# A change to a kernel

A Trainium2 kernel in raw Bass. Each change is traced through the code before it is run; then its result is given, and at the end why.

## The inputs

From the reference program:

~~~python
kernel_name = 'mk_audio_tower_d1_tok_audfeat768_r4_b19ad9'
~~~

The reference program's inputs, by name, type and shape:

~~~text
x: float32 [32, 125, 192]
L0_tok_w: float32 [192, 1]
L0_tok_b: float32 [1]
L0_attn_w_qkv: float32 [576, 192]
L0_attn_b_qkv: float32 [576]
L0_attn_w_proj: float32 [192, 192]
L0_attn_b_proj: float32 [192]
L0_attn_sw_qkv: float32 [576]
L0_attn_sw_proj: float32 [192]
L0_attn_s_a1: float32 [1]
L0_attn_s_attn: float32 [1]
L0_attn_s_a2: float32 [1]
L0_attn_s_a3: float32 [1]
L0_ffn_scale: float32 [192]
L0_ffn_gate_w: float32 [16, 192]
L0_ffn_gate_b: float32 [16]
L0_ffn_w1: float32 [16, 192, 384]
L0_ffn_b1: float32 [16, 384]
L0_ffn_w2: float32 [16, 192, 192]
L0_ffn_b2: float32 [16, 192]
~~~

## The kernel

This version passes the check below. Parts that the changes do not touch are left out, as marked.

~~~python
from contextlib import ExitStack
import numpy as np
import concourse.bass as bass
from concourse import mybir
ALU = mybir.AluOpType
ACT = mybir.ActivationFunctionType
AX = mybir.AxisListType.X
F32 = mybir.dt.float32
F16 = mybir.dt.float16
BF16 = mybir.dt.bfloat16
I8 = mybir.dt.int8
I16 = mybir.dt.int16
I32 = mybir.dt.int32
U16 = mybir.dt.uint16
B, N, C = 32, 125, 192
# ... lines 16 to 26 left out
STEP = 256
TOPK = 4
REGION = T
NBLK = E * REGION // STEP
ROWS = 128 * NT
FILL = 1024
NFILL = -(-(NBLK + 1) * STEP // FILL)
NS = T * TOPK // STEP + E - 1
UNROLL = 8
HEAD = 16
HEADQ = NQ - 2
assert (HEADQ * 4 * KEEP * TOPK - E * (STEP - 1)) // STEP >= HEAD
ROW = 2 * C + 16
OUTSIDE = 65536
XS = 16.0
WS = 64.0
# ... lines 43 to 50 left out
def audio_tower(nc, x, tok_w, tok_b, w_qkv, b_qkv, w_proj, b_proj, sw_qkv, sw_proj, s_a1, s_attn,
                s_a2, s_a3, ffn_scale, gate_w, gate_b, w1, b1, w2, b2, out):
    ctx = ExitStack()
    with ctx:
# ... lines 55 to 61 left out
        region = nc.dram_tensor("region", (NFILL * FILL // STEP, STEP, ROW), I16, kind="Internal").ap()
        region_rows = region.rearrange("k p c -> (k p) c")
        y_dram = nc.dram_tensor("expert_rows", (ROWS * TOPK, C), F32, kind="Internal").ap()
# ... lines 65 to 96 left out
        w2s = sb("w2s", [128, 4, E, C], F16)
# ... lines 98 to 153 left out
        nat_words = w2s[0:MAIN, 1, :, :].rearrange("p e c -> p (e c)").bitcast(F32)
        i8_words = w2s[0:MAIN, 3, E - 4:E, :].rearrange("p e c -> p (e c)").bitcast(I8)
# ... lines 156 to 167 left out
        meta = [carve([2, 16], I16, 2) for _ in range(UNROLL)]
        xTa = [carve([3 * STEP], I16, 2) for _ in range(4)]
        lin = [carve([2, STEP], F32, 4) for _ in range(2)]
        gsig = [carve([2, STEP], F32, 4) for _ in range(2)]
        act_f = [carve([2, STEP], F32, 4) for _ in range(2)]
        act_f += [buf[:, :, :].rearrange("p a b -> p (a b)").bitcast(F32)[:, 0:2 * STEP].rearrange("p (k n) -> p k n", k=2)
# ... lines 174 to 179 left out
        ysb = [flat[0][:, 1536 + 384 * i:1536 + 384 * i + 384].rearrange("p (j c) -> p j c", j=2) for i in range(4)]
        ybuf = [w1s[:, i // 4, 4 * (i % 4):4 * (i % 4) + 4, :].rearrange("p e f -> p (e f)").bitcast(F32) for i in range(16)]
        ybuf += [w2s[:, i // 2, 8 * (i % 2):8 * (i % 2) + 8, :].rearrange("p e f -> p (e f)").bitcast(F32) for i in range(8)]
        xTb = [buf[:, :, :].rearrange("p a b -> p (a b)").bitcast(I16)[:, 0:3 * STEP].rearrange("p (k n) -> p k n", k=3)
# ... lines 184 to 187 left out
        avE = [sb(f"avE{i}", [128, STEP], F16) for i in range(4)]
        tEb = [sb(f"tEb{i}", [128, STEP], F16) for i in range(4)]
# ... lines 190 to 228 left out
        pS = pb("pS", [128, 4, 512], F32)
        pP = pb("pP", [128, 2, 1024], BF16)
        pO = pb("pO", [128, 512], F32)
        pX = pb("pX", [128, 512], F32)
        proj_ps = pP[:, 1, 512:896].bitcast(F32)
        s_all = pS[:, :, 0:HC * KEEP]
        u_all = S_u[:, :, :].rearrange("p (j c) m -> p j (c m)", j=4)
        xsel_ps = [pS[:, 2 * i:2 * i + 2, :].rearrange("p b (t c) -> p (b t) c", t=2)[:, 0:3, 0:C] for i in range(2)]
        bc_ps = [pO[:, 0:4 * N].rearrange("p (b n) -> p b n", b=4), pX[:, 0:4 * N].rearrange("p (b n) -> p b n", b=4)]
        wT_ps = [pP[:, i, :].bitcast(F16) for i in range(2)]
        wpT_ps = pO[:, :].bitcast(BF16)[:, 0:HC * C].rearrange("p (c n) -> p c n", c=HC)
        xT_ps = pX[:, 0:C].bitcast(F16).rearrange("p (k n) -> p k n", k=3)
        v_ps = pX[0:MAIN, 0:2 * C].rearrange("p (b c) -> p b c", b=2)
        first_xT = [bank[:, 0:C].bitcast(F16).rearrange("p (k n) -> p k n", k=3) for bank in (pX, pS[:, 0, :], pS[:, 1, :])]
        first_ps = [pX] + [pS[:, j, :] for j in range(4)] + [pO]
        v_first = [bank[0:MAIN, 0:2 * C].rearrange("p (b c) -> p b c", b=2) for bank in (pX, pS[:, 0, :])]
        rT_ps = [pX[:, 0:C * m].bitcast(F16).rearrange("p (k n) -> p k n", k=3) for m in (2, 1)]
        expert_ps = pX[:, 0:3 * E].rearrange("p (i e) -> p i e", i=3)
        sum_ps = [pS[:, b, 0:C] for b in range(4)]
        rT_last = [pO[:, 0:C * m].bitcast(F16).rearrange("p (k n) -> p k n", k=3) for m in (2, 1)]
        expert_last = pO[:, 0:3 * E].rearrange("p (i e) -> p i e", i=3)
        cnt_ps = [pS[:, 0, 0:E], pO[:, 0:E]]
        tab_ps = [bank[:, 128:256].rearrange("p (v t) -> p v t", v=2) for bank in (pS[:, 1, :], pO)]
        hidG = [pP[:, i, :].bitcast(F32)[:, 0:STEP] for i in range(2)]
# ... lines 253 to 259 stand in the diff
            norm1 high1 low1 pool_steps xT_tail xr_filled xr_drained qk_cast bias_rows v_cast
            scores_ready u_ready max_ready w_ready g_ready rho_ready pow_ready sq_ready e_ready
            sum_ready sum1_ready ln_ready y_ready ratio_ready rb_ready p_ready pT_ready pTs_ready o_ready
            o8_ready oq_ready proj_ready pr_a resid stats2
            dve_chain root2 var2 ssq2 base_ready norm2 high2 low2 tT_drained ter_copied coeffs
            spread log_ready root_ready
# ... lines 266 to 272 stand in the diff
        meta_loaded = [sem(f"meta_loaded{i}") for i in range(UNROLL)]
        step_loaded = [sem(f"step_loaded{i}") for i in range(UNROLL)]
        y_sent = [sem(f"y_sent{i}") for i in range(4)]
        y_loaded = [sem(f"y_loaded{i}") for i in range(NQ)]
        x_loaded = [sem(f"x_loaded{i}") for i in range(4)]
        stage_loaded = [sem(f"stage_loaded{i}") for i in range(2)]
        K_UQ, K_X, K_IX, K_GB, K_C, K_NB2, K_KK, K_CO, K_TINY = range(9)
        def k(col):
            return kf[:, col:col + 1]
        def low_halves(eng, pairs, full, done):
            eng.tensor_tensor(pairs[:, :, C:256], full[:, :, CA:C], pairs[:, :, CA:C], ALU.subtract).then_inc(done, 1)
            eng.tensor_tensor(pairs[:, :, 256:384], full[:, :, 0:CA], pairs[:, :, 0:CA], ALU.subtract).then_inc(done, 1)
        LAST = NT + 6
        def quad_at(st, phase):
            q = (st - phase) // 3
            return q if (st - phase) % 3 == 0 and 0 <= q < NQ else None
        COEFFS, NORM, TURN, GATE, RANK, SEND = 5, 6, 7, 7, 8, 9
        TAILQ = NQ - 2
        def fill_order():
            order = []
            for st in range(LAST):
# ... lines 294 to 299 left out
                if quad_at(st, RANK) is not None:
                    order += [("rank", quad_at(st, RANK))]
                if quad_at(st, TURN) is not None:
# ... lines 303 to 305 left out
                if quad_at(st, GATE) is not None:
# ... lines 307 to 316 left out
        for st in range(LAST):
            if st <= NT and quad_at(st, SEND) is not None:
                queue += [(quad_at(st, SEND), n) for n in range(3 * TOPK)]
            if st > NT and quad_at(st, RANK) is not None and quad_at(st, RANK) < NQ - 1:
                queue += [(quad_at(st, RANK), n) for n in range(3 * TOPK)]
            room = 5 if st == NT else len(queue) if st > NT else (3, 3, 6)[st % 3]
            SENDS.append(queue[:room])
            del queue[:room]
        def tile_slots(eng, slot, count=NT + 3):
            for st in range(count):
                slot(st, st, st // 3)
        def turned(q):
            return rT_ps if q < NQ - 1 else rT_last
        def experts_of(q):
            return expert_ps if q < NQ - 1 else expert_last
        COLUMNS = ((0, FF, 0), (FF + CA, 2 * FF, FF), (FF, FF + CA, 2 * CA))
        def step_slots(eng, slot, between=None):
            for st in range(NS + 7):
                slot(st, st, st // UNROLL)
                if between is not None:
                    between(st)
# ... lines 338 to 343 stand in the diff
            return full.rearrange("p k (n j) -> p k j n", j=2)
        def active(st, lag):
            return lag <= st < NS + lag
        block = ctx.enter_context(nc.Block())
        @block.sync
        def _(sp):
            def small(dst, src):
                sp.dma_start(dst, src, allow_slow_non_contiguous=True).then_inc(s["small_loaded"], 16)
            sp.dma_start(wtok[:, :], tok_w.rearrange("c o -> (o c)").partition_broadcast(N)).then_inc(s["tok_loaded"], 16)
            sp.dma_start(sc[:, 0:1], tok_b.partition_broadcast(128), allow_slow_non_contiguous=True).then_inc(s["shift_loaded"], 16)
            for g in range(4):
                for lo, hi in ((0, SPREAD), (SPREAD, N)):
                    sp.dma_start(x_in[lo:hi, 8 * g:8 * g + 8, :],
                                 x[8 * g:8 * g + 8, lo:hi].rearrange("b n c -> n b c")).then_inc(x_loaded[g], 16)
            for col, v in enumerate((s_a1, s_attn, s_a2, s_a3)):
                small(sc[:, col + 1:col + 2], v.partition_broadcast(128))
            sp.dma_start(w_nat, w_qkv.rearrange("(j p) c -> p j c", p=MAIN)).then_inc(s["nat_loaded"], 16)
            sp.dma_start(wp_nat, w_proj.rearrange("(j p) c -> p j c", p=MAIN)).then_inc(s["nat_loaded"], 16)
            small(sw_n[:, 0:6], sw_qkv.rearrange("(j p) -> p j", p=MAIN))
            small(sw_n[:, 6:8], sw_proj.rearrange("(j p) -> p j", p=MAIN))
            small(vA[:, :], sw_qkv[2 * C:3 * C].partition_broadcast(128))
# ... lines 365 to 370 left out
            sp.wait_ge(s["pads_zeroed"], 2)
            for j in range(4):
                for dst, src in ((qkA, sw_qkv), (qkB, b_qkv)):
                    small(dst[32 * j:32 * j + DH, :],
                          src[0:2 * C].rearrange("(c j d) -> j d c", j=4, d=DH)[j])
            sp.wait_ge(s["extra_zero"], 1)
            gT = gate_w.rearrange("e c -> c e")
            for dst, src in ((extra[:, 0:E], gT[0:CA]), (extra[0:CB, E:2 * E], gT[CA:C]),
# ... lines 379 to 381 left out
                sp.dma_start(dst, src, allow_slow_non_contiguous=True).then_inc(s["extra_loaded"], 16)
            def load_pair(r, e):
                st, two = stage_in[r], bass.ds(e, 2)
# ... lines 385 to 387 left out
                for dst, src in loads:
                    sp.dma_start(dst, src.rearrange("e k f -> k e f")).then_inc(stage_loaded[r], 16)
                for p in (64, 96):
                    sp.dma_start(st[p:p + 1, :, 1152:1536], b1[two, :].unsqueeze(0)).then_inc(stage_loaded[r], 16)
                    sp.dma_start(st[p:p + 1, :, 1536:1728], b2[two, :].unsqueeze(0)).then_inc(stage_loaded[r], 16)
            sp.wait_ge(s["zeroed"], 8)
            def fill_rows(f):
                sp.dma_start(region_rows[FILL * f:FILL * f + FILL].rearrange("(p j) c -> p j c", p=128),
# ... lines 396 to 398 left out
            for dst in [y_rows[i, :, KEEP:MAIN] for i in range(3)] + [y_rows[2, :, MAIN + KEEP - 2 * TAIL:128]]:
                sp.dma_start(dst.rearrange("q p r c -> q (p r) c"),
# ... lines 401 to 403 left out
            sp.wait_ge(s["route_consts"], ROUTE_CONSTS)
            for m in range(2, E // 2 + 1):
                for f in range(*((0, 24) if m == 2 else (24, 34) if m == 3 else (34, NFILL) if m == 4 else (0, 0))):
                    fill_rows(f)
                if m < E // 2:
                    sp.wait_ge(s["stage_low"], 12 * (m - 1))
                    load_pair(m % 2, 2 * m)
            def sent(quads):
                for r in range(3):
                    sp.wait_ge(row_sent[r], 16 * 12 * len(range(r, quads, 3)))
            sent(HEADQ)
            sp.wait_ge(s["tabs_ready"], 1)
            for done in ("scores_ready", "g_ready", "rho_ready", "pow_ready", "sq_ready", "e_ready", "ratio_ready", "rb_ready"):
                sp.wait_ge(s[done], NT)
            def load_step(st, p, it):
                b = st % UNROLL
                if st >= NS:
                    return
                if st == HEAD:
                    sent(NQ)
                    sp.wait_ge(s["tabs_ready"], 3)
                late = int(st >= HEAD)
                _, (k,) = nc.values_load_multi_w_load_instructions(
# ... lines 427 to 433 stand in the diff
                             transpose=True).then_inc(step_loaded[b], 16)
                sp.dma_start(meta[b], region[bass.ds(k, 1), :, 2 * C:ROW].rearrange("o (p j) c -> p (o j) c", j=2),
                             allow_slow_non_contiguous=True).then_inc(meta_loaded[b], 16)
            step_slots(sp, load_step)
            for b in range(4):
                sp.wait_ge(y_sent[b], 32 * ((NS + 3 - b) // 4))
            for n in range(NT):
                sp.dma_start(ybuf[n], y_tiles[n]).then_inc(y_loaded[n // 3], 16)
            for q in range(NQ):
                sp.wait_ge(s["combined"], TOPK * 2 * (q + 1))
                sp.wait_ge(s["tile_out"], q + 1)
                row = 4 * KEEP * q
                sp.dma_start(out_rows[row:row + 3 * KEEP].rearrange("(i p) c -> p i c", p=KEEP),
                             xsel[0:KEEP, 3 * q:3 * q + 3, :]).then_inc(s["out_stored"], 16)
                row += 3 * KEEP
                sp.dma_start(out_rows[row:row + 64].rearrange("(i p) c -> p i c", p=TAIL),
                             xsel[MAIN:128, 3 * q:3 * q + 2, :]).then_inc(s["out_stored"], 16)
                sp.dma_start(out_rows[row + 64:row + KEEP],
                             xsel[MAIN:MAIN + KEEP - 64, 3 * q + 2, :]).then_inc(s["out_stored"], 16)
            sp.wait_ge(s["out_stored"], 16 * 3 * NQ)
        @block.gpsimd
        def _(pool):
# ... lines 456 to 472 left out
            def low_extra():
                pool.wait_ge(s["extra_high"], 3)
                for done, (dst, a, b) in enumerate(((gws[:, 1, :], extra[:, 0:E], gws[:, 0, :]),
# ... lines 476 to 478 left out
                    pool.tensor_tensor(dst, a, b, ALU.subtract).then_inc(s["extra_low"], 1)
            def low_pair(m, e, r, first, issued):
                st, two = stage_in[r], bass.ds(e, 2)
# ... lines 482 to 484 left out
                parts += [(slice(0, 128), 0, w2s, 768, C, 0), (slice(0, CB), 2, w2s, 960, C, 0)]
                parts += [(slice(96, 128), 3, w1s, 1152 + a, b - a, to) for a, b, to in COLUMNS]
                parts += [(slice(96, 128), 3, w2s, 1536, C, 0)]
                for done, (rows, kind, ws, at, width, to) in enumerate(parts):
# ... lines 489 to 494 left out
                    pool.tensor_tensor(ws[rows, min(kind + 1, 3), two, to:to + width], st[rows, :, at:at + width],
                                       ws[rows, kind, two, to:to + width], ALU.subtract).then_inc(s["stage_low"], 1)
# ... lines 497 to 526 left out
            for t, v in [(buf, XS) for buf in [tEr] + tEb] + [(buf, XS * WS) for buf in avE]:
# ... lines 528 to 539 left out
            def constants():
# ... lines 541 to 546 left out
                pool.tensor_scalar(one_ws[:, :], one_row[:, :], WS, None, ALU.mult)
                pool.wait_ge(s["small_loaded"], 16 * 21)
                pool.wait_ge(s["inv_ready"], 2)
                pool.tensor_scalar(qkA[:, :], qkA[:, :], inv[:, 0:1], 1.0 / XS, ALU.mult, ALU.mult)
                pool.tensor_scalar(qkB[:, :], qkB[:, :], inv[:, 0:1], None, ALU.mult)
                pool.tensor_scalar(vA[:, :], vA[:, :], inv[:, 0:1], 1.0 / XS, ALU.mult, ALU.mult)
                pool.tensor_scalar(vB[:, :], vB[:, :], inv[:, 0:1], None, ALU.mult)
                follow(pool.tensor_scalar(fs[:, :], fs[:, :], WS, None, ALU.mult))
# ... lines 555 to 582 left out
            def send_row(q, n):
# ... lines 584 to 586 left out
                pool.indirect_dma_start(region_rows, bass.IndirectOffsetOnAxis(ap=slots[q % 3][:, i, m:m + 1], axis=0),
# ... lines 588 to 595 left out
            def router_constants():
# ... lines 597 to 599 left out
                follow(pool.tensor_scalar(extra[:, 2 * E:], extra[:, 2 * E:], WS, None, ALU.mult))
# ... lines 601 to 606 left out
            def slot(st, n, q):
# ... lines 608 to 615 left out
                if quad_at(st, TURN) is not None and quad_at(st, TURN) < TAILQ:
# ... lines 617 to 643 left out
            def send_rows(st, p, it):
                b = (st - 7) % 4
                if active(st, 7):
                    pool.wait_ge(s["y_out"], p - 6)
                    pool.wait_ge(s["dest_ready"], p - 6)
                    settled()
                    for j in range(2):
                        pool.indirect_dma_start(y_dram, bass.IndirectOffsetOnAxis(ap=dest[(st - 7) % 8][:, j:j + 1], axis=0),
                                                ysb[b][:, j, :], None, bounds_check=ROWS * TOPK - 1,
# ... lines 653 to 659 left out
        def _(act):
            act.wait_ge(s["zeroed"], 8)
            act.activation(rs[:, 1, 0:1], zrow[:, 0:2].bitcast(F32), ACT.Sqrt)
            def whole_weights():
                act.wait_ge(s["inv_ready"], 2)
                act.wait_ge(s["nat_loaded"], 32)
                for j in range(6):
                    act.activation(w_i8[:, j, :], w_nat[:, j, :], ACT.Identity, scale=isw_n[:, j:j + 1]).then_inc(s["nat8"], 1)
                for j in range(2):
                    act.activation(wp_i8[:, j, :], wp_nat[:, j, :], ACT.Identity, scale=isw_n[:, 6 + j:7 + j]).then_inc(s["nat8"], 1)
            def widen_weights():
                act.wait_ge(s["nat8"], 8)
                act.activation(w_wide[:, :, 0:C], w_i8, ACT.Copy).then_inc(s["nat_wide"], 1)
                act.activation(w_wide[:, :, C:256], w_i8[:, :, CA:C], ACT.Copy).then_inc(s["nat_wide"], 1)
                for j in range(2):
                    act.activation(wp_wide[:, j, :, 0:DH], wp_i8[:, j, :].rearrange("p (h d) -> p h d", d=DH),
                                   ACT.Copy).then_inc(s["nat_wide"], 1)
            def take_weights():
                act.wait_ge(s["wt_ps"], 3)
                for dst, src in ((WA, wT_ps[0]), (WD, wT_ps[1])):
                    act.activation(dst[:, 0:768].rearrange("p (g d) -> p g d", d=32)[:, :, 0:DH],
                                   src[:, 0:2 * C].rearrange("p (g d) -> p g d", d=DH), ACT.Copy).then_inc(s["wt_done"], 1)
                    act.activation(dst[:, 768:768 + C], src[:, 2 * C:3 * C], ACT.Copy).then_inc(s["wt_done"], 1)
                act.activation(WpT[:, :, :], wpT_ps, ACT.Copy).then_inc(s["wt_done"], 1)
            def high_extra():
                act.wait_ge(s["extra_scaled"], 1)
                for dst, src in ((gws[:, 0, :], extra[:, 0:E]), (gws[:, 2, :], extra[:, E:2 * E]),
                                 (gws[64:128, 3, :], extra[64:128, 2 * E:3 * E])):
                    act.activation(dst, src, ACT.Copy).then_inc(s["extra_high"], 1)
            def scale_bias(loaded, r):
                st = stage_in[r]
                act.wait_ge(stage_loaded[r], loaded)
                act.activation(st[64:128, :, 1152:1344], st[64:128, :, 1152:1344], ACT.Copy, scale=WS)
                act.activation(st[64:128, :, 1536:1728], st[64:128, :, 1536:1728], ACT.Copy, scale=WS)
                act.activation(st[64:128, :, 1344:1536], st[64:128, :, 1344:1536], ACT.Identity, scale=WS,
                               bias=one_ws[64:128, :]).then_inc(s["bias_scaled"], 1)
                act.activation(st[:, :, 768:1152], st[:, :, 768:1152], ACT.Copy, scale=WS)
            def scale_w1(r):
                st = stage_in[r]
                for h in range(2):
                    act.activation(st[:, :, 384 * h:384 * h + 384], st[:, :, 384 * h:384 * h + 384], ACT.Identity,
                                   scale=fs[:, h:h + 1]).then_inc(s["stage_scaled"], 1)
            def high_bias(m, e, r):
                act.wait_ge(s["bias_scaled"], m + 1)
                for a, b, to in COLUMNS:
                    act.activation(w1s[64:128, 3, bass.ds(e, 2), to:to + b - a], stage_in[r][64:128, :, 1152 + a:1152 + b],
                                   ACT.Copy).then_inc(s["stage_high"], 1)
                act.activation(w2s[64:128, 3, bass.ds(e, 2), :], stage_in[r][64:128, :, 1536:1728],
                               ACT.Copy).then_inc(s["stage_high"], 1)
                act.wait_ge(s["stage_scaled"], m * 2 + 2)
                act.activation(w2s[:, 0:4:2, bass.ds(e, 2), :].rearrange("p k e f -> p e k f"),
                               stage_in[r][:, :, 768:1152].rearrange("p e (k f) -> p e k f", k=2),
                               ACT.Copy).then_inc(s["stage_high"], 1)
            def high_w1(e, r):
                for a, b, to in COLUMNS:
                    act.activation(w1s[:, 0:4:2, bass.ds(e, 2), to:to + b - a].rearrange("p k e f -> p e k f"),
                                   stage_in[r][:, :, 0:768].rearrange("p e (k f) -> p e k f", k=2)[:, :, :, a:b],
                                   ACT.Copy).then_inc(s["stage_high"], 1)
            def high_x(q):
                act.wait_ge(s["norm1"], 3 * q + 3)
                act.activation(xw[:, :, 0:C], xn[:, :, :], ACT.Copy).then_inc(s["high1"], 1)
            def quant_qk(q, c, at, bank=pX):
# ... lines 722 to 724 left out
                act.activation(qk8[:, c, :], bank[:, 0:384], ACT.Identity, scale=qkA[:, c:c + 1],
                               bias=qkB[:, c:c + 1]).then_inc(s["xr_drained"], 1)
            def quant_scores(n):
# ... lines 728 to 730 left out
                act.activation(u_all, s_all, ACT.Identity, scale=k(K_UQ)).then_inc(s["u_ready"], 1)
            def high_rows(q):
# ... lines 733 to 735 left out
                act.activation(rows[q % 3][:, :, 0:C], tn[:, :, :], ACT.Copy).then_inc(s["high2"], 1)
            def last_rows(q):
# ... lines 738 to 740 left out
                act.activation(tEr[0:CB, :], xTr[0:CB, 2, :], ACT.Copy).then_inc(s["ter_copied"], 1)
# ... lines 742 to 744 left out
            def row_root(q):
                act.wait_ge(s["log_ready"], q + 1)
                act.activation(rs[:, 5, 3 * q:3 * q + 3], rs[:, 5, 3 * q:3 * q + 3], ACT.Exp,
                               scale=-0.5).then_inc(s["root_ready"], 1)
            def exp_gates(q):
                act.wait_ge(s["gsub_ready"], q + 1)
                act.activation(gates[q][:, :, :], gates[q][:, :, :], ACT.Exp, scale=1.0 / (XS * WS)).then_inc(s["exp_ready"], 1)
            def base_rows(n):
                act.activation(xsel[:, n, :], xsel[:, n, :], ACT.Identity, scale=rs[:, 1, n:n + 1],
# ... lines 754 to 757 left out
            for q in range(NQ):
                act.wait_ge(s["gathered"], q + 1)
                act.activation(xsel[:, 3 * q:3 * q + 3, :], xsel_ps[q % 2], ACT.Copy).then_inc(s["evac_x"], 1)
# ... lines 761 to 783 left out
            def slot(st, n, q):
                i, nxt = st % 3, st // 3 + 1 < NQ
                if st < NT:
                    act.wait_ge(s["w_ready"], n + 1)
                    act.wait_ge(s["pow_ready"], n)
                    act.activation(S_g[:, :, :], S_w[:, :, :], ACT.Identity, scale=k(K_IX),
# ... lines 790 to 794 left out
                if 2 <= st <= NT + 1:
# ... lines 796 to 798 left out
                    act.activation(o8[:, :], pO[:, 0:384], ACT.Identity, scale=k(K_CO)).then_inc(s["o8_ready"], 1)
# ... lines 800 to 815 left out
                if 1 <= st <= NT:
# ... lines 817 to 819 left out
                    act.activation(pTs[0:KEEP, 0:8, :].rearrange("p h n -> p (h n)"), pP[0:KEEP, 0, :],
                                   ACT.Copy).then_inc(s["pTs_ready"], 1)
                    act.wait_ge(s["pT_ready"], 2 * n)
                    act.activation(pTs[0:KEEP, 8:12, :].rearrange("p h n -> p (h n)"), pP[0:KEEP, 1, 0:512],
                                   ACT.Copy).then_inc(s["pTs_ready"], 1)
                if i == 2 and st // 3 + 2 < NQ:
                    high_x(q + 2)
                if quad_at(st, NORM) is not None:
                    high_rows(quad_at(st, NORM))
                if quad_at(st, TURN) is not None:
# ... lines 830 to 832 left out
                if quad_at(st, COEFFS) is not None:
# ... lines 834 to 839 left out
                if st < NT:
                    act.wait_ge(s["ln_ready"], n + 1)
                    act.activation(S_sq[:, :, :], S_sq[:, :, :], ACT.Exp, scale=-1.0).then_inc(s["y_ready"], 1)
                if quad_at(st, COEFFS) is not None:
                    row_root(quad_at(st, COEFFS))
                if st == NT - 1:
                    for e in range(TAILQ):
                        exp_gates(e)
                if quad_at(st, RANK) is not None and quad_at(st, RANK) >= TAILQ:
                    exp_gates(quad_at(st, RANK))
            tile_slots(act, slot)
            act.activation(tv[:, 11:12], fs[:, 0:1], ACT.Gelu_apprx_sigmoid)
            high_rows(LASTQ)
            act.wait_ge(s["tails_zeroed"], 2)
            def turned_tail(st):
                if st == TURN_AT + 1:
                    last_rows(LASTQ)
                if st == NS + 2:
                    act.wait_ge(s["var2"], 1)
                    act.activation(rs[:, 1, :], rs[:, 0, :], ACT.Sqrt).then_inc(s["root2"], 1)
                    exp_gates(LASTQ)
            def gate_values(st, p, it):
# ... lines 862 to 885 stand in the diff
                                   ACT.Copy).then_inc(s["ave_ready"], 1)
# ... lines 887 to 893 stand in the diff
            act.wait_ge(s["norm2"], NT)
            act.wait_ge(s["rk_done"], NS)
            def scales(q):
                n = 3 * q + 2
                act.activation(wide_diag[:, q, TOPK, :], idh[:, :], ACT.Copy, scale=rs[:, 1, n:n + 1]).then_inc(s["scales_ready"], 1)
                act.wait_ge(s["weights_ready"], 1 + q // 4)
                for m in range(TOPK):
                    act.activation(wide_diag[:, q, m, :], idh[:, :], ACT.Copy, scale=W4[:, n, m:m + 1]).then_inc(s["scales_ready"], 1)
            for q in range(NQ + 2):
                if q < NQ:
                    base_rows(3 * q)
                    base_rows(3 * q + 1)
                    scales(q)
                if q >= 2:
                    n = 3 * (q - 2) + 2
                    act.wait_ge(s["summed"], q - 1)
                    act.activation(xsel[:, n, :], sum_ps[(q - 2) % 4], ACT.Identity,
                                   bias=rs[:, 0, n:n + 1]).then_inc(s["tile_out"], 1)
        @block.vector
        def _(dve):
            chain = [0]
# ... lines 915 to 978 left out
            def lower_parts(full, rows_):
                for p in (64, 96):
                    link(dve.tensor_tensor(full[p:128, :], full[p:128, :], rows_[p:128, :], ALU.subtract))
                    dve.tensor_copy(rows_[p:128, :], full[p:128, :]).then_inc(s["bias_rows"], 1)
                    dve.wait_ge(s["bias_rows"], 2 * (rows_ is p_rows) + 1 + (p == 96))
# ... lines 984 to 997 left out
            def scale_x(part):
                dve.wait_ge(s["root1"], part + 1)
                link(dve.reciprocal(rs[:, 2, FIRST[part]], rs[:, 1, FIRST[part]]))
                link(dve.tensor_scalar(rs[:, 3, FIRST[part]], rs[:, 2, FIRST[part]], XS, None, ALU.mult))
# ... lines 1002 to 1022 left out
            def norm_x(q):
                for i in range(3):
                    if i == 0:
                        dve.wait_ge(s["low1"], 2 * q)
                    dve.tensor_scalar(xn[:, i, :], xsel[:, 3 * q + i, :], mv[:, 3 * q + i, 0:1],
                                      rs[:, 3, bass.ds(3 * q + i, 1)], ALU.subtract, ALU.mult).then_inc(s["norm1"], 1)
            def evac_xT(i, at, bank=xT_ps):
                dve.wait_ge(s["xr_filled"], at + 1)
                dve.tensor_copy(xT[:, :, 3 * MAIN + TAIL * i:3 * MAIN + TAIL * (i + 1)], bank[:, :, MAIN:128]).then_inc(s["xT_tail"], 1)
                dve.tensor_copy(xT[:, :, MAIN * i:MAIN * i + MAIN], bank[:, :, 0:MAIN]).then_inc(s["xr_drained"], 1)
            def quant_v(q, h, at, bank=v_ps):
# ... lines 1034 to 1036 left out
                dve.tensor_tensor(v8[0:MAIN, 2 * h:2 * h + 2, :], bank, vA[0:MAIN, :].unsqueeze(1).broadcast_to([MAIN, 2, C]),
# ... lines 1038 to 1070 left out
            def norm_rows(q):
# ... lines 1072 to 1074 left out
                link(dve.scalar_tensor_tensor(newton[:, 1, :], newton[:, 0, :], -0.5 * XS, rs[:, 4, cols], ALU.mult, ALU.mult))
                link(dve.scalar_tensor_tensor(rs[:, 5, cols], newton[:, 1, :], 1.5 * XS, rs[:, 5, cols], ALU.add, ALU.mult))
# ... lines 1077 to 1084 left out
            def evac_rT(q, m):
# ... lines 1086 to 1088 left out
                dst = xTr[:, :, 0:256] if m == 0 else xTr[:, :, 256:384]
                dve.tensor_copy(dst, turned(q)[m]).then_inc(s["xr_drained"], 1)
# ... lines 1091 to 1153 left out
            def slot(st, n, q):
# ... lines 1155 to 1204 left out
                if quad_at(st, NORM) is not None:
# ... lines 1206 to 1210 left out
                if quad_at(st, TURN) is not None:
# ... lines 1212 to 1217 left out
                if quad_at(st, TURN) is not None:
                    evac_rT(quad_at(st, TURN), 1)
                if quad_at(st, COEFFS) is not None:
                    row_coeffs(quad_at(st, COEFFS))
                if quad_at(st, RANK) is not None:
                    find_slots(quad_at(st, RANK))
                if quad_at(st, NORM) is not None and quad_at(st, NORM) >= TAILQ:
# ... lines 1225 to 1243 left out
                if quad_at(st, GATE) is not None:
# ... lines 1245 to 1249 left out
            def step_blocks(late):
# ... lines 1251 to 1258 left out
                link(dve.tensor_scalar(nbi[:, 0, :], cnt[:, :], float((STEP - 1) * late), None, ALU.add))
# ... lines 1260 to 1279 left out
                link(dve.scalar_tensor_tensor(tv[:, 5:6], tv[:, 0:1], float(REGION // STEP), tv[:, 3:4], ALU.mult, ALU.add))
# ... lines 1281 to 1289 left out
            def step_table(late):
# ... lines 1291 to 1300 left out
                dve.tensor_scalar(own[:, first:first + count], tab_ps[late][:, 1, 0:count], float(STEP), pcol[:, 2:3], ALU.mult,
                                  ALU.add).then_inc(s["own_ready"], 1)
# ... lines 1303 to 1311 left out
            dve.wait_ge(s["own_ready"], 1)
            dve.wait_ge(s["tails_zeroed"], 6)
            def last_quad(st):
# ... lines 1315 to 1319 left out
                if st == RANK_AT:
                    find_slots(LASTQ)
                if st == COUNT_AT:
                    step_blocks(1)
                if st == SPREAD_AT:
                    step_table(1)
                if WEIGH_AT <= st < WEIGH_AT + NQ:
                    order_experts(st - WEIGH_AT)
                if st == WEIGH_AT + NQ:
                    dve.tensor_scalar(rs[:, 0, :], mv2[:, :, 1], LN_EPS, None, ALU.add).then_inc(s["var2"], 1)
                if st == HEAD:
                    dve.wait_ge(s["own_ready"], 2)
                if st == NS + 4:
                    base_coeffs()
                    for half in range(2):
                        weigh(half)
            def expert_values(st, p, it):
                r, u = st % 2, st % UNROLL
                o, b = 1 - r, (st - 1) % 4
                f = (st - 2) % 4
                g = (st - 4) % 4
# ... lines 1341 to 1347 stand in the diff
                                      ALU.subtract).then_inc(s["lot_ready"], 1)
                if active(st, 1):
                    m = (st - 1) % UNROLL
                    tags = meta[m].bitcast(F32)
                    dve.wait_ge(meta_loaded[m], it * 16 + 16 * ((u - 1) // UNROLL) + 16)
                    if st >= 9:
                        dve.wait_ge(y_sent[b], it * 64 + 32 * ((u - 1) // 4) - 32)
# ... lines 1355 to 1361 stand in the diff
                    dve.tensor_scalar(lin[r], hidLC[r], -6.0 * XS * WS, 8.0 * XS * WS, ALU.max,
                                      ALU.min).then_inc(s["l_done"], 1)
                    if st >= 6:
                        dve.wait_ge(s["ave_ready"], p - 5)
                        dve.wait_ge(s["lo_ready"], p - 5)
                        dve.wait_ge(s["lot_ready"], p - 5)
                    dve.wait_ge(s["l_done"], p - 1)
                    dve.scalar_tensor_tensor(act_f[f], gsig[r], G7, lin[r], ALU.min, ALU.mult).then_inc(s["a_ready"], 1)
                if active(st, 1):
                    dve.wait_ge(s["rk_done"], p)
                    with nc.allow_low_precision(reason="sums of whole numbers below two to the power of 24"):
                        dve.tensor_reduce(dest[(st - 1) % 8][:, :], rkj[o][:, :, :], AX, ALU.add).then_inc(s["dest_ready"], 1)
            step_slots(dve, expert_values, last_quad)
            dve.wait_ge(s["weights_ready"], 2)
            for q in range(NQ):
                for m in range(TOPK):
                    for i in range(2):
                        n = 3 * q + i
                        if m == 0:
                            dve.wait_ge(y_loaded[q], 48)
                            dve.wait_ge(s["base_ready"], 2 * q + i + 1)
# ... lines 1383 to 1387 left out
        def _(pe):
# ... lines 1389 to 1399 left out
            for g in range(NQ):
# ... lines 1401 to 1403 left out
                pe.matmul((pO, pX)[g % 2][:, 0:4 * N], ones[0:N, :], diag[g % 4].rearrange("p b n -> p (b n)"),
# ... lines 1405 to 1407 left out
            for g in range(NQ - 3, NQ):
                gather(g)
                if g == NQ - 3:
                    pe.wait_ge(s["ranked"], 4 * NQ - 4)
                    pe.wait_ge(s["nat_wide"], 4)
                    for kind in range(2):
                        for j in range(6):
                            ins = pe.transpose(wT_ps[kind][:, MAIN * j:MAIN * j + MAIN],
                                               w_wide[:, j, 128 * kind:128 * kind + 128], idh[0:MAIN, 0:MAIN])
# ... lines 1417 to 1424 left out
            def transpose_x(i, at, bank=xT_ps):
                pe.wait_ge(s["xr_drained"], at)
                src = xw[:, i, :]
                pe.transpose(bank[:, 0, :], src[:, 0:CA], idh[:, :])
                pe.transpose(bank[:, 1, :], src[:, 256:384], idh[:, :])
                pe.transpose(bank[:, 2, :], src[:, CA:CA + 128], idh[:, :]).then_inc(s["xr_filled"], 1)
            def project_qk(q, c, at, bank=pX):
                pe.wait_ge(s["xr_drained"], at)
                pe.wait_ge(s["xT_tail"], 3 * q + 3)
                for kind, W in enumerate((WA, WA, WD)):
                    ins = pe.matmul(bank[:, 0:384], W[:, 128 * c:128 * c + 128], xT[:, kind, :],
                                    start=kind == 0, stop=kind == 2)
                ins.then_inc(s["xr_filled"], 1)
            def project_v(q, h, at, bank=v_ps):
                pe.wait_ge(s["xr_drained"], at)
                for b in range(2):
                    i = 2 * h + b
                    for kind, W in enumerate((WA, WA, WD)):
                        pe.matmul(bank[:, b, :], xT[:, kind, MAIN * i:MAIN * i + MAIN], W[:, 768:768 + C], start=kind == 0, stop=False)
                    ins = pe.matmul(bank[:, b, :], one_of[:, :].broadcast_to([128, MAIN]), v_rows, start=False, stop=True)
                ins.then_inc(s["xr_filled"], 1)
            def scores(n, Q, i, r):
                pe.wait_ge(s["qk_cast"], 6 * Q + 6)
                pe.wait_ge(s["u_ready"], n)
                for c in range(HC):
                    for rows, at, m, b in ((slice(0, MAIN), MAIN * i, MAIN, i),
                                           (slice(MAIN, 128), 3 * MAIN + TAIL * i, TAIL, 3)):
                        for j in range(4):
                            blk = slice(32 * j, 32 * j + 32)
                            ins = pe.matmul(pS[rows, j, KEEP * c:KEEP * c + KEEP], qT[r][blk, c, at:at + m],
# ... lines 1455 to 1469 left out
            def turn_rows(q, m):
                pe.wait_ge(s["low2"], 2 * q + 2)
                pe.wait_ge(s["xr_drained"], fill("rows", q, m))
                for i in ((0, 1), (2,))[m]:
                    src, cols = rows[q % 3][:, i, :], slice(128 * (i % 2), 128 * (i % 2) + 128)
                    for kind, lo in enumerate((0, 2 * CA, CA)):
                        ins = pe.transpose(turned(q)[m][:, kind, cols], src[:, lo:lo + 128], idh[:, :])
                ins.then_inc(s["xr_filled"], 1)
            def gate_rows(q):
# ... lines 1479 to 1484 left out
                for i in range(3):
                    cols = slice(128 * i, 128 * i + 128)
                    for n, (lhs, kind) in enumerate(((xTr[:, 0, cols], 0), (xTr[:, 0, cols], 1), (xTr[:, 1, cols], 0),
                                                     (xTr[:, 2, cols], 2), (tEr[:, cols], 3))):
                        ins = pe.matmul(experts_of(q)[:, i, :], lhs, gws[:, kind, :], start=n == 0, stop=n == 4)
                ins.then_inc(s["xr_filled"], 1)
            def rank_rows(q):
# ... lines 1492 to 1495 left out
                dst = experts_of(q)
                pe.matmul(dst, ones_h[:, :], first_slot[:, :].unsqueeze(1).broadcast_to([128, 3, E]), start=True, stop=False)
                for n in range(3 * q):
                    pe.matmul(dst, ones_h[:, :], times(n), start=False, stop=False)
                for i in range(3):
                    for m in range(i):
                        pe.matmul(dst[:, i, :], ones_h[:, :], masks[:, 3 * q + m, :], start=False, stop=False)
                    ins = pe.matmul(dst[:, i, :], lowi[:, :], masks[:, 3 * q + i, :], start=False, stop=i == 2)
# ... lines 1504 to 1518 left out
            def slot(st, n, q):
# ... lines 1520 to 1551 left out
                if quad_at(st, RANK) is not None:
                    rank_rows(quad_at(st, RANK))
                if quad_at(st, TURN) is not None:
# ... lines 1555 to 1569 left out
                if 1 <= st <= NT:
# ... lines 1571 to 1576 left out
                    for c in range(HC):
                        for j in range(4):
                            for b, lo, hi in ((ip, 0, MAIN), (3, MAIN, 128)):
                                ins = pe.matmul(pO[32 * j:32 * j + 32, 128 * c + lo:128 * c + hi],
# ... lines 1581 to 1587 left out
                if quad_at(st, GATE) is not None:
# ... lines 1589 to 1594 left out
            pe.wait_ge(s["own_ready"], 1)
# ... lines 1596 to 1598 left out
            def load_words(a, b):
                _, more = nc.values_load_multi_w_load_instructions(
                    packw[0:1, 1 + a:1 + b], [mybir.EngineType.PE],
                    skip_runtime_bounds_check_because="each of the eight fields of four bits is cut out before it is used")
# ... lines 1603 to 1606 left out
            def last_quad(st):
# ... lines 1608 to 1613 left out
                    rank_rows(LASTQ)
                if st == COUNT_AT:
                    count_rows(1)
                if st == SPREAD_AT:
                    spread_table(1)
                if st == WORDS_AT:
                    pe.wait_ge(s["tabs_ready"], 4)
                    load_words(HEAD // 8, 8)
            def products(st, p, it):
                r, u = st % 2, st % UNROLL
                if active(st, 2):
                    b = (st - 2) % UNROLL
                    pe.wait_ge(step_loaded[b], it * 16 + 16 * ((u - 2) // UNROLL) + 16)
                    pe.wait_ge(s["te_copied"], p - 1)
                    if st >= 4:
                        pe.wait_ge(s["l_done"], p - 3)
                        pe.wait_ge(s["gs_ready"], p * 2 - 6)
                    k_ = expert(st - 2)
                    x3, tail = xTb[b].bitcast(F16), tEb[(st - 2) % 4]
                    for window, dst in enumerate((hidG[r], hidC[r], hidL[r])):
                        for n, (kind, rhs) in enumerate(((0, x3[:, 0, :]), (0, x3[:, 2, :]), (1, x3[:, 0, :]),
# ... lines 1635 to 1641 stand in the diff
                    pe.wait_ge(s["hi_ready"], p - 4)
# ... lines 1643 to 1657 stand in the diff
            for q in range(NQ):
                n = 3 * q + 2
                pe.wait_ge(s["scales_ready"], 5 * q + 5)
                if q >= 4:
                    pe.wait_ge(s["tile_out"], q - 3)
                pe.matmul(sum_ps[q % 4], wide_diag[:, q, TOPK, :], xsel[:, n, :], start=True, stop=False)
                pe.wait_ge(y_loaded[q], 48)
                for m in range(TOPK):
                    ins = pe.matmul(sum_ps[q % 4], wide_diag[:, q, m, :], ybuf[n][:, C * m:C * m + C], start=False, stop=m == TOPK - 1)
                ins.then_inc(s["summed"], 1)
_INS = ['x', 'L0_tok_w', 'L0_tok_b', 'L0_attn_w_qkv', 'L0_attn_b_qkv', 'L0_attn_w_proj', 'L0_attn_b_proj',
        'L0_attn_sw_qkv', 'L0_attn_sw_proj', 'L0_attn_s_a1', 'L0_attn_s_attn', 'L0_attn_s_a2', 'L0_attn_s_a3',
        'L0_ffn_scale', 'L0_ffn_gate_w', 'L0_ffn_gate_b', 'L0_ffn_w1', 'L0_ffn_b1', 'L0_ffn_w2', 'L0_ffn_b2']
_OUTS = [((B, KEEP, C), 'float32')]
def kernel(**inputs):
    import numpy as _np
    import concourse.bacc as _bacc
    from concourse import mybir as _mybir
    from concourse.bass_utils import run_bass_kernel_spmd as _run
    nc = _bacc.Bacc("TRN2", target_bir_lowering=False, num_devices=1)
    arrays, args = {}, []
    for name in _INS:
        a = _np.ascontiguousarray(inputs[name])
        arrays[f"in_{name}_dram"] = a
        args.append(nc.dram_tensor(f"in_{name}_dram", a.shape, _mybir.dt.from_np(a.dtype), kind="ExternalInput").ap())
    for i, (shape, dtype) in enumerate(_OUTS):
        dt = _mybir.dt.from_np(_np.dtype(dtype))
        args.append(nc.dram_tensor(f"out_{i}_dram", shape, dt, kind="ExternalOutput").ap())
# ... lines 1686 to 1689 left out
~~~

## The check

Each version is built for the chip and then run in the instruction-level simulator with its race detector on. The run must end, and the outputs must be finite and agree with the reference within bounds. A version can fail by a data race, a semaphore race, a deadlock, NaN or inf, wrong values, a read of memory that it has not written, or a refusal by the build. The simulator fills memory that was never written with NaN and refuses most reads of bytes that still belong to an earlier tile.

## Change 1, to the kernel above

~~~diff
--- before.py
+++ after.py
@@ -253,7 +253,9 @@
         hidL = [pS[:, 2 * i, 0:STEP] for i in range(2)]
         hidC = [pS[:, 2 * i + 1, 0:STEP] for i in range(2)]
         hidLC = [pS[:, 2 * i:2 * i + 2, 0:STEP] for i in range(2)]
-        y_ps = pX[:, 0:2 * C].rearrange("p (j c) -> p j c", j=2)
+        y_banks = [bank[:, 0:2 * C].rearrange("p (j c) -> p j c", j=2) for bank in (pX, pO)]
+        def y_ps(n):
+            return y_banks[n % 2 if n >= Y_APART else 0]
         names = """inv_ready kf_ready pool_chain tok_loaded shift_loaded small_loaded pads_zeroed nat_loaded nat8 nat_wide zeroed wt_ps wt_done consts
             iota_ready masks_ready
             scored score_ready diag_ready bcast tied ranked picked gathered evac_x stat_a stat_b var1 root1
@@ -266,7 +268,7 @@
             stage_scaled bias_scaled stage_high stage_low extra_loaded extra_scaled extra_high extra_low extra_zero
             rows_zeroed route_consts masked gsub_ready exp_ready slots_ready
             counted tabs_spread table_cols tabs_ready own_ready weights_ready
-            h_ready hl_ready l_done gs_ready a_ready hi_ready lo_ready lot_ready ave_ready te_copied mm2_done y_out dest_ready
+            products_done l_done gs_ready a_ready hi_ready lo_ready lot_ready ave_ready te_copied y_out dest_ready
             tails_zeroed rk_done scales_ready summed tile_out combined out_stored""".split()
         s = {n: sem(n) for n in names}
         row_sent = [sem(f"row_sent{i}") for i in range(3)]
@@ -338,6 +340,7 @@
         LASTQ = NQ - 1
         TURN_AT, GATE_AT, RANK_AT, COUNT_AT, SPREAD_AT, WORDS_AT, WEIGH_AT = 2, 4, 5, 6, 7, HEAD + 1, 20
         ROUTE_CONSTS = 38
+        Y_APART = SPREAD_AT
         WIDEN_AT = 2
         FIRST = (slice(0, 3), slice(3, NT))
         def by_half(full):
@@ -427,7 +430,7 @@
                     tabi[0:1, late, st - HEAD * late:st - HEAD * late + 1], [mybir.EngineType.SP], min_val=0, max_val=NBLK,
                     skip_runtime_bounds_check_because="the table's column of rows is held below by zero and above by NBLK")
                 if st >= UNROLL:
-                    sp.wait_ge(s["hl_ready"], p - (UNROLL - 1))
+                    sp.wait_ge(s["products_done"], p - (UNROLL - 1))
                     sp.wait_ge(s["te_copied"], p - (UNROLL - 1))
                     sp.wait_ge(s["dest_ready"], p - (UNROLL - 1))
                 sp.dma_start(xTb[b], region[bass.ds(k, 1), :, 0:2 * C].rearrange("o n c -> (o n) c"),
@@ -862,24 +865,23 @@
                 r, u = st % 2, st % UNROLL
                 b = (st - 6) % 4
                 if active(st, 6):
-                    act.wait_ge(s["mm2_done"], p - 5)
+                    act.wait_ge(s["products_done"], p - 2)
                     if st >= 10:
                         act.wait_ge(y_sent[b], it * 64 + 32 * ((u - 6) // 4))
-                    act.activation(ysb[b], y_ps, ACT.Copy, scale=1.0 / (XS * WS * WS)).then_inc(s["y_out"], 1)
+                    act.activation(ysb[b], y_ps(st - 6), ACT.Copy, scale=1.0 / (XS * WS * WS)).then_inc(s["y_out"], 1)
                 if active(st, 2):
-                    act.wait_ge(s["h_ready"], p * 2 - 3)
+                    act.wait_ge(s["products_done"], p - 1)
                     if st >= 4:
                         act.wait_ge(s["a_ready"], p - 3)
                     act.activation(gsig[r][:, 0, :], hidG[r], ACT.Gelu_apprx_sigmoid,
                                    scale=1.0 / (XS * WS)).then_inc(s["gs_ready"], 1)
-                    act.wait_ge(s["h_ready"], p * 2 - 2)
                     act.activation(gsig[r][64:128, 1, :], hidC[r][0:CB, :], ACT.Gelu_apprx_sigmoid,
                                    scale=1.0 / (XS * WS)).then_inc(s["gs_ready"], 1)
                 b = (st - 3) % 4
                 if active(st, 3):
                     act.wait_ge(s["a_ready"], p - 2)
                     if st >= 7:
-                        act.wait_ge(s["mm2_done"], p - 6)
+                        act.wait_ge(s["products_done"], p - 3)
                     act.activation(av[b][:, 0:3:2, :].rearrange("p k (j n) -> p k j n", j=2), by_half(act_f[b]),
                                    ACT.Copy).then_inc(s["hi_ready"], 1)
                     act.activation(avE[b][0:CB, :].rearrange("p (j n) -> p j n", j=2), by_half(act_f[b])[64:128, 1],
@@ -887,7 +889,7 @@
                 if active(st, 0):
                     act.wait_ge(step_loaded[u], it * 16 + 16)
                     if st >= 4:
-                        act.wait_ge(s["hl_ready"], p - 3)
+                        act.wait_ge(s["products_done"], p - 3)
                     act.activation(tEb[st % 4][0:CB, :], xTb[u][0:CB, 1, :].bitcast(F16), ACT.Copy).then_inc(s["te_copied"], 1)
             step_slots(act, gate_values, turned_tail)
             act.wait_ge(s["coeffs"], 1)
@@ -1341,7 +1343,7 @@
                 if active(st, 4):
                     dve.wait_ge(s["hi_ready"], p - 3)
                     if st >= 8:
-                        dve.wait_ge(s["mm2_done"], p - 7)
+                        dve.wait_ge(s["products_done"], p - 4)
                     parts, halves = av[g].rearrange("p k (j n) -> p k j n", j=2), by_half(act_f[g])
                     dve.tensor_tensor(parts[:, 1], halves[:, 0], parts[:, 0], ALU.subtract).then_inc(s["lo_ready"], 1)
                     dve.tensor_tensor(parts[0:CB, 2], halves[64:128, 1], parts[64:128, 2],
@@ -1355,7 +1357,7 @@
                     dve.scalar_tensor_tensor(rkj[o][:, :, 0:TOPK], tags[:, :, 0:TOPK], own[:, st - 1:st],
                                              tags[:, :, TOPK:2 * TOPK], ALU.is_gt, ALU.add).then_inc(s["rk_done"], 1)
                 if active(st, 2):
-                    dve.wait_ge(s["hl_ready"], p - 1)
+                    dve.wait_ge(s["products_done"], p - 1)
                     dve.wait_ge(s["gs_ready"], p * 2 - 2)
                     if st >= 4:
                         dve.wait_ge(s["a_ready"], p - 3)
@@ -1635,7 +1637,6 @@
                                                          (2, x3[:, 1, :]), (3, tail[:, :]))):
                             ins = pe.matmul(dst, w1s[:, kind, bass.ds(k_, 1), 128 * window:128 * window + 128].rearrange("p o f -> p (o f)"),
                                             rhs, start=n == 0, stop=n == 4)
-                        ins.then_inc(s["hl_ready" if dst is hidL[r] else "h_ready"], 1)
                 if active(st, 5):
                     g = (st - 5) % 4
                     k_ = expert(st - 5)
@@ -1643,15 +1644,18 @@
                     pe.wait_ge(s["lo_ready"], p - 4)
                     pe.wait_ge(s["lot_ready"], p - 4)
                     pe.wait_ge(s["ave_ready"], p - 4)
+                    if st - 5 == Y_APART:
+                        pe.wait_ge(s["own_ready"], 2)
                     if st >= 6:
-                        pe.wait_ge(s["y_out"], p - 5)
+                        pe.wait_ge(s["y_out"], p - 5 if st - 5 <= Y_APART else p - 6)
                     for j in range(2):
                         tok = slice(128 * j, 128 * j + 128)
                         for n, (lhs, kind) in enumerate(((av[g][:, 0, tok], 0), (av[g][:, 0, tok], 1), (av[g][:, 1, tok], 0),
                                                          (av[g][:, 2, tok], 2), (avE[g][:, tok], 3))):
-                            ins = pe.matmul(y_ps[:, j, :], lhs, w2s[:, kind, bass.ds(k_, 1), :].rearrange("p o f -> p (o f)"),
+                            ins = pe.matmul(y_ps(st - 5)[:, j, :], lhs, w2s[:, kind, bass.ds(k_, 1), :].rearrange("p o f -> p (o f)"),
                                             start=n == 0, stop=n == 4)
-                    ins.then_inc(s["mm2_done"], 1)
+                if active(st, 2) or active(st, 5):
+                    ins.then_inc(s["products_done"], 1)
             step_slots(pe, products, last_quad)
             pe.wait_ge(s["l_done"], NS)
             pe.wait_ge(s["gs_ready"], 2 * NS)
~~~

### Trace

1. The hunks in order.
 - `y_ps` becomes a function over `y_banks = (pX, pO)`: pX for n below `Y_APART`, otherwise by n % 2.
 - Semaphores `h_ready`, `hl_ready` and `mm2_done` go, and `products_done` comes.
 - `Y_APART = SPREAD_AT` = 7.
 - SP: the reuse wait of `xTb` changes its name.
 - ACT: the waits of the y drain, of both `gsig` activations, of `av`/`avE` reuse and of `tEb` reuse change; the second `h_ready` wait goes.
 - DVE: the waits of the low parts and of `lin`/`act_f` change.
 - PE: one increment per slot replaces up to four. A wait on `own_ready` 2 is added at block 7, and the `y_out` wait loosens to `p - 6` after block 7.

2. What does `products_done` count? `step_slots` calls `slot(st, st, st // UNROLL)`, so p = st. PE increments when `active(st, 2) or active(st, 5)`, that is for every st from 2 to NS+4 without a gap (NS is well above 3). After slot s the count is s-1. In slots 2 to 4 `ins` is the last hidL matmul; in slots 5 to NS+1 it is the last y matmul, issued after the hidden ones; in NS+2 to NS+4 only y matmuls exist. The Trainium skill's TensorE page states that MATMULs start and complete in program order, so this one increment covers every matmul of the slot. Total NS+3.

3. Each wait, translated.
 - y drain of block st-6, produced in PE slot st-1: count st-2. The code has `p - 2`. At st=6: 4, which is slot 5, block 0. Last, st=NS+5: NS+3, the final value. It is reached.
 - `gsig` at st reads hidG and hidC of slot st: st-1. The code has `p - 1`. The removed second wait covered hidC, which the same count covers.
 - `lin` reads `hidLC[r]` of slot st: `p - 1`, exact.
 - `av`/`avE` for block st-3 replace block st-7, read by PE in slot st-2: st-3. The code has `p - 3`. At st=7: 4, slot 5, block 0.
 - The low parts of block st-4 replace block st-8, read in slot st-3: st-4. The code has `p - 4`.
 - `tEb[st % 4]` replaces block st-4, read in slot st-2: st-3. The code has `p - 3`. At st=4: 1, slot 2, block 0.
 - `xTb[b]` on SP replaces block st-8, read in slot st-6: st-7 = `p - (UNROLL - 1)`. At st=8: 1, slot 2.
 All seven name exactly the needed slot; no value is short by one.

4. Is there a new cycle? The ACT and DVE waits on hidden products now also need the y matmuls of the same PE slot. PE slot st needs:
 - `y_out` p-5 while block ≤ 7. After ACT slot s the count is s-5, so this is ACT slot st. In that slot the drain stands before the `gsig` wait and itself needs only PE slot st-1.
 - `hi_ready` and `ave_ready` p-4: ACT slot st-2.
 - `lo_ready` and `lot_ready` p-4: after DVE slot s the count is s-3, so DVE slot st-1.
 - `l_done` p-3 and `gs_ready` 2p-6: slot st-2. `te_copied` p-1: ACT slot st-2.
 By hand at st=6: ACT drains block 0 (products 4, PE slot 5), `y_out` 1; PE's y matmuls of block 1 wait for 1 and go on; products 5; ACT `gsig` waits 5 and goes on; DVE likewise. The drain also waits on `y_sent` from st=10, block st-10, which Pool sends in its slot st-3 after `y_out` p-6, an earlier ACT slot. Every edge goes to an earlier slot or to an earlier line of the same slot. No cycle results.

5. The `between` calls. PE's last-quad work in slots 2 to 7 runs after its slot's products. DVE's find_slots, step_blocks and step_table run after its slots 5, 6 and 7. PE slot 5 newly gates ACT and DVE slot 5, but of DVE and ACT it needs only DVE slot 4's low parts and ACT slot 3. DVE's `between(4)` would need PE's `between(4)`, which is issued before PE slot 5. The order remains consistent. The bodies of these helpers are partly left out.

6. Bank alternation. Blocks 0 to 6 use pX; 7 pO; 8 pX; 9 pO.
 - Block 7, st=12: `own_ready` 2 and `y_out` 7, blocks 0 to 6 drained.
 - Block 8, st=13: p-6 = 7, block 6 (last in pX) drained.
 - Block 9, st=14: 8, block 7 (last in pO) drained.
 - Block 20, st=25: 19, blocks 0 to 18, and block 18 had pX.
 - Last block NS-1, st=NS+4: NS-2, blocks to NS-3.
 ACT picks `y_ps(st - 6)` and PE `y_ps(st - 5)`, both the block number. While ACT drains one bank PE fills the other, so no same-bank access of two engines arises. The first matmul of each j has `start=True`. The second start clears the bits of the whole bank, but j=0 is already finished by then and its data stays; this held in pX too.

7. Does pO still have another user at st=12? Its views are `rT_last`, `expert_last`, `cnt_ps[1]` and `tab_ps[1]`; earlier attention uses precede the step loop. PE writes these by `between(7)`. DVE reads `rT_last`, `expert_last` and `cnt_ps[1]` before step_table(1), on a strictly FIFO engine. `tab_ps[1]` is read by the `own` tensor_scalar that increments `own_ready`. Could another `tab_ps` read follow it in the left-out lines 1303 to 1311? The lines do not show it. The older half uses the same guard: `tab_ps[0]` lies in pS bank 1, where hidC[0] is written, and PE has `own_ready` 1 before that loop. A second bound is stronger: at st=12 PE has waited `lo_ready` 8, incremented in DVE slot 11, long after all of `between(7)` in DVE's FIFO. So even a later table read has finished.

8. Does the new `own_ready` wait block? By the same `lo_ready` edge DVE has already passed step_table(1), so it is met. The semaphore gets one increment per table, 2 in all, and DVE waits for 2 at HEAD as well.

9. pO later: `order_experts`, the weighing and `base_coeffs` sit on DVE; their bodies are left out. The views of pO declared in the printed lines give them nothing there. The final sums go to pS after `l_done` NS and `gs_ready` 2·NS.

10. Names and shapes. `y_ps` reads `Y_APART` only when called, after its assignment. pO is [128, 512] F32, so 384 columns fit one bank. The printed lines hold no remaining use of the removed names. `products_done` has one incrementing engine, so no two sources can meet one wait.

11. Weighing. The riskiest new access is block 7's write into pO while the routing tables live there; `own_ready` 2, backed by `lo_ready` 8, closes it. Next is the loosened `p - 6`, closed by the block-8 and block-9 counts. The translated counts are exact and the waits form no cycle. The version is expected to pass; what remains is a left-out user of pO or of an old name.

Verdict before the run: it passes the check (chance of passing: 92 in 100).

### Result

The version passed the check. It also gave the right result on a Trainium2 chip.

## Why change 1 passed

A near version failed with a data race:

~~~text
PsumBankConflict: PSUM bank conflict (core 0): PE WRITE(pS) and the earlier DVE READ(pS) both use PSUM bank 0, partitions 0-31, and nothing orders them: the earlier instruction is DVE instruction #908 and engine PE is only synchronized with DVE instructions through #906.
Prior Instruction I-6792 : DVE TensorScalarPtr wait:S[a_ready]>=1 out=[dt.float32@arena_set+1664:[[6144, 128], [1, 512]]] in=[dt.float32@pS_set:[[2048, 128], [512, 2], [1, 256]], -6144, 8192] op0=AluOpType.max reverse0=False op1=AluOpType.min reverse1=False apply_transpose=False is_tensor_scalar_addr=False is_scalar_tensor_tensor=False is_tensor_tensor_scan=False negate_second_output=False  update:S[l_done]++1
[cut]
~~~

From that version to this one:

~~~diff
--- before.py
+++ after.py
@@ -254,5 +254,7 @@
         hidC = [pS[:, 2 * i + 1, 0:STEP] for i in range(2)]
         hidLC = [pS[:, 2 * i:2 * i + 2, 0:STEP] for i in range(2)]
-        y_ps = [pX[:, 0:2 * C].rearrange("p (j c) -> p j c", j=2), pS[:, 0:2, STEP:STEP + C]]
+        y_banks = [bank[:, 0:2 * C].rearrange("p (j c) -> p j c", j=2) for bank in (pX, pO)]
+        def y_ps(n):
+            return y_banks[n % 2 if n >= Y_APART else 0]
         names = """inv_ready kf_ready pool_chain tok_loaded shift_loaded small_loaded pads_zeroed nat_loaded nat8 nat_wide zeroed wt_ps wt_done consts
             iota_ready masks_ready
@@ -339,4 +341,5 @@
         TURN_AT, GATE_AT, RANK_AT, COUNT_AT, SPREAD_AT, WORDS_AT, WEIGH_AT = 2, 4, 5, 6, 7, HEAD + 1, 20
         ROUTE_CONSTS = 38
+        Y_APART = SPREAD_AT
         WIDEN_AT = 2
         FIRST = (slice(0, 3), slice(3, NT))
@@ -866,5 +869,5 @@
                     if st >= 10:
                         act.wait_ge(y_sent[b], it * 64 + 32 * ((u - 6) // 4))
-                    act.activation(ysb[b], y_ps[st % 2], ACT.Copy, scale=1.0 / (XS * WS * WS)).then_inc(s["y_out"], 1)
+                    act.activation(ysb[b], y_ps(st - 6), ACT.Copy, scale=1.0 / (XS * WS * WS)).then_inc(s["y_out"], 1)
                 if active(st, 2):
                     act.wait_ge(s["products_done"], p - 1)
@@ -1642,11 +1645,13 @@
                     pe.wait_ge(s["lot_ready"], p - 4)
                     pe.wait_ge(s["ave_ready"], p - 4)
-                    if st >= 7:
-                        pe.wait_ge(s["y_out"], p - 6)
+                    if st - 5 == Y_APART:
+                        pe.wait_ge(s["own_ready"], 2)
+                    if st >= 6:
+                        pe.wait_ge(s["y_out"], p - 5 if st - 5 <= Y_APART else p - 6)
                     for j in range(2):
                         tok = slice(128 * j, 128 * j + 128)
                         for n, (lhs, kind) in enumerate(((av[g][:, 0, tok], 0), (av[g][:, 0, tok], 1), (av[g][:, 1, tok], 0),
                                                          (av[g][:, 2, tok], 2), (avE[g][:, tok], 3))):
-                            ins = pe.matmul(y_ps[st % 2][:, j, :], lhs, w2s[:, kind, bass.ds(k_, 1), :].rearrange("p o f -> p (o f)"),
+                            ins = pe.matmul(y_ps(st - 5)[:, j, :], lhs, w2s[:, kind, bass.ds(k_, 1), :].rearrange("p o f -> p (o f)"),
                                             start=n == 0, stop=n == 4)
                 if active(st, 2) or active(st, 5):
~~~

The easiest place to break was the second home of the y product, because consecutive blocks should alternate banks that no other engine is reading. The near version used `pS[:, 0:2, STEP:STEP + C]`, in the same banks as `hidLC[0]`, only in other columns. Its message names a DVE read of pS with `wait:S[a_ready]>=1`. By `a_ready` p - 3 that is slot 4, r = 0, banks 0 and 1. The unordered PE write is likely block 0 in slot 5, where `y_ps[st % 2]` chose pS. There `l_done` p - 3 = 2 reaches only DVE slot 3, and `lo_ready` 1 comes from DVE slot 4 before its `lin` instruction. The rule, from the message and the skill page on PSUM, is that two engines on one bank and quadrant must be ordered, even at disjoint columns.

This version takes pO, which no printed step product uses. Its routing tables end with `step_table(1)`. Until block 7 all y stays in pX behind `y_out` p - 5; at block 7 `own_ready` 2 guards pO, and `lo_ready` 8, from DVE slot 11, follows that table work too. After that, p - 6 covers the block two back: block 9 waits for 8, so block 7 is drained.

The trace in hindsight. Step 6 decided it, with step 7: the alternate bank is pO, each reuse waits for the block two back, and block 7 enters after the tables. Steps 2 and 3 recount correctly: slot s leaves `products_done` at s - 1, NS + 3 in all. Steps 5, 7 and 9 rested partly on left-out helper bodies, step 10 on left-out uses of old names. The pass settles those doubts for the simulator, and the run on a chip gave the right result. The near version's fault is absent: y products no longer enter pS.

To carry over. When a matmul output gets a second PSUM buffer, list every engine's use of that whole bank in each 32-partition quadrant, not just of its columns, and check that the writer waits for the last read of the bank's previous use.
